# A change to a kernel

A Trainium2 kernel in raw Bass. Each change is traced through the code before it is run; then its result is given, and at the end why.

## The inputs

The reference program's inputs, by name, type and shape:

~~~text
x: float32 [30000, 128]
src: int32 [30000]
dst: int32 [30000]
node_vec1: float32 [30000, 1]
L0_gnn_W_fc: float32 [128, 128]
L0_gnn_gamma: float32 [128]
L0_gnn_beta: float32 [128]
L1_gnn_W1: float32 [256, 128]
L1_gnn_b1: float32 [128]
L1_gnn_W2: float32 [128, 1]
L1_gnn_b2: float32 [1]
L1_gnn_gamma: float32 [128]
L1_gnn_beta: float32 [128]
~~~

## The kernel

This version passes the check below. Lines that stand in the diff are not repeated here, as marked.

~~~python
from contextlib import ExitStack
import concourse.bass as bass
from concourse import mybir
F32 = mybir.dt.float32
BF16 = mybir.dt.bfloat16
I32 = mybir.dt.int32
ALU = mybir.AluOpType
ACT = mybir.ActivationFunctionType
P = 128
EPS = 1e-5
N_CONSTS = 12
BN_STEPS = 7
BANK_PAIR = [0, 2, 4, 6, 2]
ACT_NORM_FROM = 3
BIG = 1.6e38
PEELED = 2
ROWS = 125
TPC = 4
CHUNK = ROWS * TPC
ESLOTS = 3
NPART = 120
TPN = 5
# ... lines 23 to 34 stand in the diff
    N, D = x.shape
    E = src.shape[0]
    assert N == E and D == P and E % (CHUNK * ESLOTS) == 0
    EC = E // CHUNK
    ET = E // ROWS
    PER_PART = N // NPART
    NCH = PER_PART // TPN
    EROWS = E // NPART
    HALVES = EROWS // ROWS
    assert HALVES == 2 and NCH % NSLOTS == 0 and PER_PART * NPART == N
    keep_dram = nc.dram_tensor("keep_scratch", (E,), BF16, kind="Internal").ap()
    gate_dram = nc.dram_tensor("gate_scratch", (E,), BF16, kind="Internal").ap()
    hout_dram = nc.dram_tensor("hout_scratch", (N, D), F32, kind="Internal").ap()
    x1_dram = nc.dram_tensor("x1_scratch", (N, D), F32, kind="Internal").ap()
    agg_dram = nc.dram_tensor("agg_scratch", (N, D), F32, kind="Internal").ap()
    def node_chunk(table, c):
        return table.rearrange("(p j) f -> p j f", p=NPART)[:, bass.ds(c * TPN, TPN), :]
    with ExitStack() as ctx:
        def sb(name, shape, dt=F32):
            return ctx.enter_context(nc.sbuf_tensor(name, shape, dt))
        def sem(name):
# ... lines 56 to 63 stand in the diff
            at, views = 0, []
            for n in sizes:
                views.append(arena[:, at:at + n])
                at += n
            assert at <= ARENA, at
            return views
        SRC, DST, END = range(3)
        idx_all = sb("idx_all", [P, EC + ESLOTS, 3, TPC], I32)
        idx_now = sb("idx_now", [P, ESLOTS, 3, TPC], I32)
        ident = sb("ident", [P, P])
        w_fc_sb = sb("w_fc_sb", [P, P])
        w_fcT = sb("w_fcT", [P, P])
        w1_sb = sb("w1_sb", [P, 2, P])
        w2_col = sb("w2_col", [P, 1])
# ... lines 78 to 96 stand in the diff
        rows_y = [v.rearrange("p (t f) -> p t f", f=D) for v in V[6:9]]
        xsT, xdT, zsT, e_t, delta = V[9:14]
        gmax = V[14:17]
        c_t, ex_t = V[17:19]
        den, num, y_t = V[19:22], V[22:25], V[25]
        hid, att_w = V[12], V[13]
        msg = V[17]
        aggT = V[19:22]
# ... lines 105 to 120 stand in the diff
        shifted = sem("shifted")
        ident_zero = sem("ident_zero")
        ident_ready = sem("ident_ready")
        small = sem("small")
        tables = sem("tables")
        idx_turned = sem("idx_turned")
# ... lines 127 to 133 stand in the diff
                gathered=sems(f"gathered{n}_", ESLOTS), gates=sems(f"gates{n}_", ESLOTS),
                scattered=sems(f"scattered{n}_", ESLOTS), staged=sem(f"staged{n}"),
                turned=sem(f"turned{n}"), copied=sem(f"copied{n}"), product=sem(f"product{n}"),
                zs_copied=sem(f"zs_copied{n}"), weight=sem(f"weight{n}"), y_turned=sem(f"y_turned{n}"),
                y_rows=sem(f"y_rows{n}"), y_ready=sem(f"y_ready{n}"), logit=sem(f"logit{n}"))
        L0, L1 = edge_sems(0), edge_sems(1)
        e_ready, carry_ready, gmax_ready, delta_ready = (sem(s) for s in ("e_ready", "carry_ready", "gmax_ready", "delta_ready"))
        act_step, exps_ready, w_ready, den_ready, num_ready = (sem(s) for s in ("act_step", "exps_ready", "w_ready", "den_ready", "num_ready"))
        rec_ready, ln_small = sem("rec_ready"), sem("ln_small")
        msg_ready = sem("msg_ready")
# ... lines 144 to 157 stand in the diff
            loads = [(src_i, src.rearrange("(p j) -> p j", p=NPART)),
                     (dst_i, dst.rearrange("(p j) -> p j", p=NPART)),
                     (w_fc_sb[:, :], w_fc), (w1_sb[:, :, :], w1.rearrange("(a k) h -> k a h", a=2)),
                     (w2_col[:, :], w2), (b1_col, col(b1)), (b2_col, b2.partition_broadcast(P)),
                     (g0_col, col(gamma0)), (be0_col, col(beta0)),
                     (g1_row[:, :], gamma1.partition_broadcast(NPART)),
                     (be1_row[:, :], beta1.partition_broadcast(NPART)),
                     (snorm_sb[:, :], snorm.rearrange("(p j) o -> p (j o)", p=NPART))]
            assert len(loads) == N_CONSTS
            for to, fr in loads:
                sp.dma_start(to, fr).then_inc(consts, 16)
            sp.wait_ge(minus_one, 1)
            last = (NPART - 1) * EROWS
            sp.dma_start(nxt_i[0:NPART - 1, :], dst[1:last + 1].rearrange("(p j) -> p j", j=EROWS)).then_inc(shifted, 16)
            sp.dma_start(nxt_i[NPART - 1:NPART, 0:EROWS - 1], dst[last + 1:E].rearrange("(p j) -> p j", p=1)).then_inc(shifted, 16)
            sp.dma_start(prv_i[0:1, 1:EROWS], dst[0:EROWS - 1].rearrange("(p j) -> p j", p=1)).then_inc(shifted, 16)
            sp.dma_start(prv_i[1:NPART, :], dst[EROWS - 1:E - 1].rearrange("(p j) -> p j", j=EROWS)).then_inc(shifted, 16)
# ... lines 175 to 219 stand in the diff
        def _(pool):
            pool.memset(nxt_i, -1)
            pool.memset(prv_i, -1).then_inc(minus_one, 1)
            pool.memset(zeros, 0.0).then_inc(zeros_ready, 1)
            pool.memset(ident[:, :], 0.0).then_inc(ident_zero, 1)
            pool.wait_ge(ident_zero, 1)
            pool.affine_select(out=ident[:, :], in_=ident[:, :], compare_op=ALU.not_equal, fill=1.0, base=0,
                               pattern=[[-1, P]], channel_multiplier=1).then_inc(ident_ready, 1)
            def gather(L, table, k, u, i):
                if later(k, ESLOTS):
                    pool.wait_ge(L["turned"], k - ESLOTS + 1)
                    pool.nop(nofuse=True)
                if later(k, 2 * ESLOTS):
                    pool.wait_ge(L["scattered"][u], (i - 1) * 16 * TPC)
                pool.tensor_copy(idx_now[0:ROWS, u, :, :],
                                 idx_all[0:ROWS, bass.ds(k, 1), :, :].rearrange("r o n t -> r (o n) t")).then_inc(L["staged"], 1)
                pool.wait_ge(L["staged"], k + 1)
                pool.nop(nofuse=True)
                for t in range(TPC):
                    for n, rows in ((SRC, rows_s), (DST, rows_d)):
                        pool.indirect_dma_start(
                            out=rows[u][0:ROWS, t, :], out_offset=None, in_=table,
                            in_offset=bass.IndirectOffsetOnAxis(ap=idx_now[0:ROWS, u, n, t:t + 1], axis=0),
                        ).then_inc(L["gathered"][u], 16)
            def scatter(L, table, k, u):
                pool.wait_ge(L["y_rows"], k + 1)
                pool.nop(nofuse=True)
                for t in range(TPC):
                    pool.indirect_dma_start(
# ... lines 249 to 257 stand in the diff
                    for u in range(ESLOTS):
                        gather(L, table, i * ESLOTS + u, u, i)
                        scatter(L, result, i * ESLOTS + u - ESLOTS, u)
                for u in range(ESLOTS):
                    pool.wait_ge(L["scattered"][u], (EC // ESLOTS - 1) * 16 * TPC)
                    pool.tensor_copy(idx_now[0:ROWS, u, END, :], idx_all[0:ROWS, EC + u, END, :]).then_inc(L["staged"], 1)
                    pool.wait_ge(L["staged"], EC + u + 1)
# ... lines 265 to 274 stand in the diff
            pe.wait_ge(consts, 16 * N_CONSTS)
            pe.wait_ge(tables, 3)
            for n, tab in enumerate((src_f, dst_f, end_f)):
                for h in range(HALVES):
                    mm = pe.transpose(banks[n][0:ROWS, h * NPART:(h + 1) * NPART],
                                      tab[:, h * ROWS:(h + 1) * ROWS], ident[0:NPART, 0:NPART])
                mm.then_inc(idx_turned, 1)
            pe.transpose(banks[3][:, 0:P], w_fc_sb[:, :], ident[:, :]).then_inc(idx_turned, 1)
            def turn(L, k, u, i):
                pe.wait_ge(L["gathered"][u], (i + 1) * 32 * TPC)
                if later(k, 1):
                    pe.wait_ge(L["copied"], k)
                for bank, rows in ((0, rows_s), (1, rows_d)):
                    for t in range(TPC):
                        mm = pe.transpose(banks[bank][:, t * ROWS:(t + 1) * ROWS], rows[u][0:ROWS, t, :], ident[0:ROWS, 0:ROWS])
                mm.then_inc(L["turned"], 1)
            def turn_back(L, k, ys):
                pe.wait_ge(L["y_ready"], k + 1)
                if later(k, 1):
                    pe.wait_ge(L["y_rows"], k)
                for t in range(TPC):
                    mm = pe.transpose(banks[4][0:ROWS, t * D:(t + 1) * D], ys[:, t * ROWS:(t + 1) * ROWS], ident[:, :])
                mm.then_inc(L["y_turned"], 1)
            def step0(k, u, i):
                turn(L0, k, u, i)
                pe.wait_ge(L0["copied"], k + 1)
                if later(k, 1):
                    pe.wait_ge(L0["zs_copied"], k)
                    pe.wait_ge(e_ready, k)
                pe.matmul(banks[2][:, 0:CHUNK], w_fcT[:, :], xsT, start=True, stop=True)
                pe.matmul(banks[3][:, 0:CHUNK], w_fcT[:, :], xdT, start=True, stop=True).then_inc(L0["product"], 1)
# ... lines 306 to 328 stand in the diff
                if later(k, 1):
                    pe.wait_ge(L1["zs_copied"], k)
                pe.matmul(banks[2][:, 0:CHUNK], w1_sb[:, 0, :], xsT, start=True, stop=False)
                pe.matmul(banks[2][:, 0:CHUNK], w1_sb[:, 1, :], xdT, start=False, stop=True).then_inc(L1["product"], 1)
                if later(k, 1):
                    turn_back(L1, k - 1, aggT[(u - 1) % ESLOTS])
                pe.wait_ge(L1["zs_copied"], k + 1)
# ... lines 336 to 346 stand in the diff
                    act.wait_ge(free, k + 1 - lag)
                act.copy(xsT, banks[0][:, 0:CHUNK])
                act.copy(xdT, banks[1][:, 0:CHUNK]).then_inc(L["copied"], 1)
            def copy_rows(L, k, u, i):
                act.wait_ge(L["y_turned"], k + 1)
                if later(k, ESLOTS):
                    act.wait_ge(L["scattered"][u], i * 16 * TPC)
                act.copy(rows_y[u][0:ROWS], banks[4][0:ROWS, :].rearrange("p (t f) -> p t f", f=D)).then_inc(L["y_rows"], 1)
            def step0(k, u, i):
                copy_in(L0, k, L0["product"], 1)
                act.wait_ge(L0["product"], k + 1)
                if later(k, 1):
                    act.wait_ge(w_ready, k)
                act.copy(zsT, banks[2][:, 0:CHUNK]).then_inc(L0["zs_copied"], 1)
                if later(k, 1):
                    copy_rows(L0, k - 1, (u - 1) % ESLOTS, i if u else i - 1)
                act.wait_ge(delta_ready, k + 1)
                if later(k, 1):
                    act.wait_ge(num_ready, k)
                act.activation(c_t, delta, ACT.Relu).then_inc(act_step, 1)
                act.activation(ex_t, delta, ACT.Relu, scale=-1.0).then_inc(act_step, 1)
# ... lines 368 to 395 stand in the diff
                copy_in(L1, k, msg_ready, 1)
                act.wait_ge(L1["product"], k + 1)
                if later(k, 1):
                    act.wait_ge(L1["logit"], k)
                act.activation(hid, banks[2][:, 0:CHUNK], ACT.Relu, bias=b1_col).then_inc(L1["zs_copied"], 1)
                if later(k, 1):
                    copy_rows(L1, k - 1, (u - 1) % ESLOTS, i if u else i - 1)
                act.wait_ge(L1["logit"], k + 1)
                if later(k, 1):
# ... lines 405 to 420 stand in the diff
            dve.memset(eps_col, EPS)
            dve.memset(eps_n[:, :], EPS)
            dve.wait_ge(consts, 16 * N_CONSTS)
            dve.wait_ge(shifted, 64)
            dve.tensor_copy(src_f, src_i).then_inc(tables, 1)
            dve.tensor_copy(dst_f, dst_i).then_inc(tables, 1)
            dve.tensor_tensor(same_f, dst_i, nxt_i, ALU.is_equal).then_inc(small, 1)
            dve.wait_ge(small, 1)
            dve.wait_ge(tables, 2)
            dve.scalar_tensor_tensor(out=end_f, in0=same_f, scalar=float(N), in1=dst_f, op0=ALU.mult, op1=ALU.add).then_inc(tables, 1)
            dve.tensor_tensor(keep_b, dst_i, prv_i, ALU.is_equal).then_inc(tables, 1)
            dve.tensor_scalar(gate_b, same_f, 2 * BIG, -BIG, ALU.mult, ALU.add).then_inc(tables, 1)
            dve.tensor_copy(w2_wide[:, :], w2_col[:, 0:1].to_broadcast([P, P])).then_inc(tables, 1)
            for n, first in ((SRC, 0), (DST, 0), (END, ESLOTS)):
                dve.wait_ge(idx_turned, n + 1)
                for h in range(HALVES):
                    last = dve.tensor_copy(idx_all[0:ROWS, first:first + EC, n, h::HALVES],
                                           banks[n][0:ROWS, h * NPART:(h + 1) * NPART].rearrange("r (k t) -> r k t", k=EC))
                last.then_inc(idx_ready, 1)
            dve.wait_ge(idx_turned, 4)
            dve.tensor_copy(w_fcT[:, :], banks[3][:, 0:P]).then_inc(idx_ready, 1)
            dve.wait_ge(gates_stored, 32)
            dve.wait_ge(idx_ready, 4)
            dve.memset(gmax[0][:, 0:1], -BIG).then_inc(carry_ready, 1)
            def step0(k, u, i):
                dve.wait_ge(L0["zs_copied"], k + 1)
                dve.tensor_tensor(e_t, banks[3][:, 0:CHUNK], zsT, ALU.mult).then_inc(e_ready, 1)
                prev = gmax[(u - 1) % ESLOTS]
                first = not later(k, 1)
                if not first:
                    dve.wait_ge(gmax_ready, k)
                    dve.tensor_copy(gmax[u][:, 0:1], prev[:, CHUNK:CHUNK + 1]).then_inc(carry_ready, 1)
                dve.wait_ge(e_ready, k + 1)
                dve.wait_ge(L0["gates"][u], loads_done(i))
                dve.tensor_tensor_scan(gmax[u][:, 1:CHUNK + 1], e_t, gate_t[u][:, 0:CHUNK],
                                       -BIG if first else prev[:, CHUNK:CHUNK + 1], ALU.max, ALU.min).then_inc(gmax_ready, 1)
                dve.wait_ge(carry_ready, k + 1)
                dve.wait_ge(gmax_ready, k + 1)
                dve.tensor_tensor(delta, e_t, gmax[u][:, 0:CHUNK], ALU.subtract).then_inc(delta_ready, 1)
                dve.wait_ge(exps_ready, k + 1)
                d, dp = den[u], den[(u - 1) % ESLOTS]
                q, qp = num[u], num[(u - 1) % ESLOTS]
                dve.tensor_tensor(e_t, ex_t, zsT, ALU.mult).then_inc(w_ready, 1)
                dve.tensor_tensor_scan(d, c_t, ex_t, 0.0 if first else dp[:, CHUNK - 1:CHUNK], ALU.mult, ALU.add).then_inc(den_ready, 1)
                dve.wait_ge(w_ready, k + 1)
                dve.tensor_tensor_scan(q, c_t, e_t, 0.0 if first else qp[:, CHUNK - 1:CHUNK], ALU.mult, ALU.add).then_inc(num_ready, 1)
                dve.wait_ge(den_ready, k + 1)
                dve.wait_ge(num_ready, k + 1)
                if later(k, 1):
                    dve.wait_ge(L0["y_turned"], k)
# ... lines 471 to 477 stand in the diff
                dve.bn_stats(st0[:, bass.ds(2 * c, 1), :].rearrange("p o s -> p (o s)"), banks[pair][:, 0:3 * NPART])
                dve.bn_stats(st0[:, bass.ds(2 * c + 1, 1), :].rearrange("p o s -> p (o s)"), banks[pair + 1][:, 0:2 * NPART]).then_inc(stats0, 1)
            def scale_rows(c, u, i):
# ... lines 481 to 491 stand in the diff
            dve.wait_ge(bn_sqrt, 1)
            dve.reciprocal(rs_col, sd_col).then_inc(bn_step, 1)
            dve.wait_ge(bn_step, 2)
            dve.tensor_tensor(a_col, g0_col, rs_col, ALU.mult).then_inc(bn_step, 1)
            dve.wait_ge(bn_step, 3)
            dve.tensor_tensor(ma_col, mv0[:, 0:1], a_col, ALU.mult).then_inc(bn_step, 1)
# ... lines 498 to 532 stand in the diff
            dve.tensor_tensor(m_d, me, mo, ALU.subtract).then_inc(ln_small, 1)
            dve.tensor_tensor(v_s, qe, qo, ALU.add).then_inc(ln_small, 1)
            dve.wait_ge(ln_small, 3)
            dve.tensor_tensor(m_d, m_d, m_d, ALU.mult).then_inc(ln_step, 1)
            dve.tensor_scalar(v_s, v_s, 1.0 / D, None, ALU.mult).then_inc(ln_step, 1)
            dve.wait_ge(ln_step, 2)
            dve.scalar_tensor_tensor(out=v_q, in0=m_d, scalar=0.25, in1=v_s, op0=ALU.mult, op1=ALU.add).then_inc(ln_step, 1)
            dve.wait_ge(ln_sqrt, 1)
            dve.reciprocal(rstd1, v_s).then_inc(ln_step, 1)
            dve.wait_ge(ln_step, 4)
            dve.scalar_tensor_tensor(out=mb1, in0=m_s, scalar=-0.5, in1=rstd1, op0=ALU.mult, op1=ALU.mult).then_inc(ln_step, 1)
# ... lines 544 to 550 stand in the diff
                dve.wait_ge(L1["weight"], k + 1)
                if later(k, 1):
                    dve.wait_ge(L1["y_ready"], k)
                dve.tensor_tensor(msg, att_w, xsT, ALU.mult).then_inc(msg_ready, 1)
                dve.wait_ge(msg_ready, k + 1)
                dve.wait_ge(L1["gates"][u], loads_done(i))
                if later(k, ESLOTS):
# ... lines 558 to 604 stand in the diff
    import numpy as _np
    import concourse.bacc as _bacc
    from concourse import mybir as _mybir
    from concourse.bass_utils import run_bass_kernel_spmd as _run
    nc = _bacc.Bacc("TRN2", target_bir_lowering=False, num_devices=1)
    arrays, args = {}, []
    for name in _INS:
        a = _np.ascontiguousarray(inputs[name])
        arrays[f"in_{name}"] = a
        args.append(nc.dram_tensor(f"in_{name}", a.shape, _mybir.dt.from_np(a.dtype), kind="ExternalInput").ap())
    out = nc.dram_tensor("out_0", inputs["x"].shape, _mybir.dt.float32, kind="ExternalOutput").ap()
    gnn_two_layers(nc, *args, out)
    r = _run(nc, [arrays], core_ids=[0])
    return r.results[0]["out_0"]
~~~

## The check

Each version is built for the chip and then run in the instruction-level simulator with its race detector on. The run must end, and the outputs must be finite and agree with the reference within bounds. A version can fail by a data race, a semaphore race, a deadlock, NaN or inf, wrong values, a read of memory that it has not written, or a refusal by the build. The simulator fills memory that was never written with NaN and refuses most reads of bytes that still belong to an earlier tile.

## Change 1, to the kernel above

~~~diff
--- before.py
+++ after.py
@@ -23,12 +23,18 @@
 NSLOTS = 5
 def later(k, n):
     return not isinstance(k, int) or k >= n
-def loop_steps(eng, count, slots, step):
+def pipeline(eng, count, slots, *stages):
+    def step(k, u, i):
+        for lag, fn in stages:
+            if later(k, lag) and (not isinstance(k, int) or k - lag < count):
+                fn(k - lag, (u - lag) % slots, i + (u - lag) // slots)
     for k in range(PEELED * slots):
         step(k, k % slots, k // slots)
     with eng.Fori(PEELED, count // slots) as i:
         for u in range(slots):
             step(i * slots + u, u, i)
+    for k in range(count, count + max(lag for lag, _ in stages)):
+        step(k, k % slots, k // slots)
 def loads_done(i):
     return 16 * (i + 1)
 def gnn_two_layers(nc, x, src, dst, snorm, w_fc, gamma0, beta0, w1, b1, w2, b2, gamma1, beta1, out):
@@ -56,8 +62,16 @@
             return ctx.enter_context(nc.semaphore(name))
         def sems(name, n):
             return [sem(f"{name}{i}") for i in range(n)]
-        banks = [ctx.enter_context(nc.psum_tensor(f"bank{i}", [P, 512], F32)) for i in range(8)]
-        nodes = sb("nodes", [NPART, PER_PART, D])
+        psum = ctx.enter_context(nc.psum_tensor("psum", [P, 8 * 512], F32))
+        banks = [psum[:, 512 * i:512 * (i + 1)] for i in range(8)]
+        CW = TPN * D
+        node_table = sb("node_table", [P, NCH * CW])
+        def node_cols(c):
+            return node_table[:, bass.ds(c * CW, TPN * NPART)]
+        def node_rows(c):
+            return node_table[0:NPART, bass.ds(c * CW, CW)].rearrange("p (j f) -> p j f", f=D)
+        def node_row(c, j):
+            return node_table[0:NPART, bass.ds(c * CW + j * D, D)]
         ARENA = 16400
         arena = sb("arena", [P, ARENA])
         def carve(sizes):
@@ -78,19 +92,17 @@
         w2_wide = sb("w2_wide", [P, P])
         cols = sb("cols", [P, 16])
         b1_col, b2_col, g0_col, be0_col = (cols[:, i:i + 1] for i in range(4))
-        eps_col, sd_col, rs_col, a_col, ma_col, b_col = (cols[:, i:i + 1] for i in range(4, 10))
-        mv0 = cols[:, 10:12]
+        eps_col, sd_col, rs_col, a_col, ma_col, b_col, na_col, nb_col = (cols[:, i:i + 1] for i in range(4, 12))
+        mv0 = cols[:, 12:14]
         g1_row = sb("g1_row", [NPART, D])
         be1_row = sb("be1_row", [NPART, D])
-        a_row = sb("a_row", [NPART, D])
-        b_row = sb("b_row", [NPART, D])
         snorm_sb = sb("snorm_sb", [NPART, PER_PART])
         A = carve([EROWS] * 9)
         src_i, dst_i, nxt_i, prv_i = (a[0:NPART].bitcast(I32) for a in A[0:4])
         src_f, dst_f, same_f, end_f = (a[0:NPART] for a in A[4:8])
         bf = A[8][0:NPART].bitcast(BF16)
         keep_b, gate_b = bf[:, 0:EROWS], bf[:, EROWS:2 * EROWS]
-        ZER = 640
+        ZER = max(TPN, TPC) * D
         V = carve([TPC * D] * 9 + [CHUNK] * 5 + [CHUNK + 1] * 3 + [CHUNK] * 9 + [CHUNK // 2] * 3 + [ZER])
         rows_s = [v.rearrange("p (t f) -> p t f", f=D) for v in V[0:3]]
         rows_d = [v.rearrange("p (t f) -> p t f", f=D) for v in V[3:6]]
@@ -105,16 +117,16 @@
         gate_t = [v.bitcast(BF16) for v in V[26:29]]
         zeros = V[29]
         NV = carve([TPN * D] * (4 * NSLOTS) + [PER_PART * 6] + [PER_PART] * 6)
+        relu_c, exp_c = ([v[:, 0:TPN * NPART] for v in NV[NSLOTS * i:NSLOTS * (i + 1)]] for i in (1, 2))
         nview = [v[0:NPART].rearrange("p (j f) -> p j f", f=D) for v in NV[0:4 * NSLOTS]]
         nx, nv, ne, no = (nview[NSLOTS * i:NSLOTS * (i + 1)] for i in range(4))
         st1 = NV[20][0:NPART].rearrange("p (j s) -> p j s", s=6)
         m_s, m_d, v_s, v_q, rstd1, mb1 = (v[0:NPART] for v in NV[21:27])
-        a_wide = sb("a_wide", [P, NPART])[:, :]
-        b_wide = sb("b_wide", [P, NPART])[:, :]
         st0 = sb("st0", [P, 2 * NCH, 6])
+        st3 = sb("st3", [NPART, NSLOTS, TPN, 6])
         st2 = sb("st2", [NPART, NSLOTS, TPN, 6])
-        mv2 = sb("mv2", [NPART, NSLOTS, TPN, 2])
-        rs2 = sb("rs2", [NPART, NSLOTS, TPN])
+        mvA, mvB = (sb(n, [NPART, NSLOTS, TPN, 2]) for n in ("mvA", "mvB"))
+        rsA, mbA, rsB, mbB = (sb(n, [NPART, NSLOTS, TPN]) for n in ("rsA", "mbA", "rsB", "mbB"))
         eps_n = sb("eps_n", [NPART, 1])
         consts = sem("consts")
         minus_one = sem("minus_one")
@@ -127,7 +139,8 @@
         idx_ready = sem("idx_ready")
         gates_stored = sem("gates_stored")
         zeros_ready = sem("zeros_ready")
-        zeroed = sem("zeroed")
+        hout_zeroed = sem("hout_zeroed")
+        agg_zeroed = sem("agg_zeroed")
         block = ctx.enter_context(nc.Block())
         def edge_sems(n):
             return dict(
@@ -144,14 +157,15 @@
         hout_loaded = sems("hout_loaded", NSLOTS)
         kept = sem("kept")
         scaled, node_turned, stats0 = sem("scaled"), sem("node_turned"), sem("stats0")
-        bn_step, bn_sqrt, ab_turned, ab_ready = sem("bn_step"), sem("bn_sqrt"), sem("ab_turned"), sem("ab_ready")
+        bn_step, bn_sqrt = sem("bn_step"), sem("bn_sqrt")
         x_loaded = sems("x_loaded", NSLOTS)
-        va_ready, v_ready, neg_ready, elu_ready, t_ready, s_ready = (sem(s) for s in ("va_ready", "v_ready", "neg_ready", "elu_ready", "t_ready", "s_ready"))
+        neg_ready, pos_ready, exp_ready, elu_ready, elu_turned, s_ready = (
+            sem(s) for s in ("neg_ready", "pos_ready", "exp_ready", "elu_ready", "elu_turned", "s_ready"))
         stats1, ln_step, ln_sqrt, norm_dve, norm_act = (sem(s) for s in ("stats1", "ln_step", "ln_sqrt", "norm_dve", "norm_act"))
         x1_stored = sem("x1_stored")
         agg_loaded = sems("agg_loaded", NSLOTS)
         out_stored = sems("out_stored", NSLOTS)
-        n2 = {s: sem("n2_" + s) for s in ("att", "st", "mv", "sd", "rs", "xb", "t", "s", "stb", "mvb", "sdb", "rsb", "out")}
+        n2 = {s: sem("n2_" + s) for s in ("att", "xb", "t", "s", "stA", "mvA", "sdA", "rsA", "mbA", "normA", "stB", "mvB", "sdB", "rsB", "mbB", "normB")}
         @block.sync
         def _(sp):
             col = lambda v: v.rearrange("(p o) -> p o", o=1)
@@ -175,45 +189,45 @@
             sp.wait_ge(tables, 6)
             sp.dma_start(keep_dram.rearrange("(p j) -> p j", p=NPART), keep_b).then_inc(gates_stored, 16)
             sp.dma_start(gate_dram.rearrange("(p j) -> p j", p=NPART), gate_b).then_inc(gates_stored, 16)
-            sp.wait_ge(zeros_ready, 1)
-            def zero_rows(c):
-                sp.dma_start(node_chunk(hout_dram, c), zeros[0:NPART].rearrange("p (j f) -> p j f", f=D)).then_inc(zeroed, 16)
-                sp.dma_start(node_chunk(agg_dram, c), zeros[0:NPART].rearrange("p (j f) -> p j f", f=D)).then_inc(zeroed, 16)
-            with sp.Fori(0, NCH) as c:
-                zero_rows(c)
             sp.wait_ge(gates_stored, 32)
-            def gate_load(L, table, used):
+            def gate_load(L, table, used, zero=None):
                 def step(k, u, i):
                     if later(k, ESLOTS):
                         sp.wait_ge(used, k - ESLOTS + 1)
                     sp.dma_start(gate_t[u][:, 0:CHUNK], table[bass.ds(k * CHUNK, CHUNK)].partition_broadcast(P)).then_inc(L["gates"][u], 16)
+                    if zero is not None:
+                        sp.dma_start(zero[bass.ds(k * CHUNK, CHUNK), :].rearrange("(p t) f -> p t f", t=TPC),
+                                     zeros[0:ROWS, 0:TPC * D].rearrange("p (t f) -> p t f", f=D)).then_inc(agg_zeroed, 16)
                 return step
-            loop_steps(sp, EC, ESLOTS, gate_load(L0, gate_dram, gmax_ready))
+            pipeline(sp, EC, ESLOTS, (0, gate_load(L0, gate_dram, gmax_ready, agg_dram)))
             for u in range(ESLOTS):
                 sp.wait_ge(L0["scattered"][u], 16 * TPC * (EC // ESLOTS))
             def hout_load(c, u, i):
                 if later(c, NSLOTS):
                     sp.wait_ge(scaled, c - NSLOTS + 1)
                 sp.dma_start(nx[u], node_chunk(hout_dram, c)).then_inc(hout_loaded[u], 16)
-            loop_steps(sp, NCH, NSLOTS, hout_load)
+            pipeline(sp, NCH, NSLOTS, (0, hout_load))
             def x_load(c, u, i):
                 if later(c, NSLOTS):
                     sp.wait_ge(s_ready, c - NSLOTS + 1)
                 sp.dma_start(nx[u], node_chunk(x, c)).then_inc(x_loaded[u], 16)
             sp.wait_ge(scaled, NCH)
-            loop_steps(sp, NCH, NSLOTS, x_load)
+            pipeline(sp, NCH, NSLOTS, (0, x_load))
             with sp.Fori(0, NCH) as c:
                 sp.wait_ge(norm_dve, c + 1)
                 sp.wait_ge(norm_act, c + 1)
-                sp.dma_start(node_chunk(x1_dram, c), nodes[:, bass.ds(c * TPN, TPN), :]).then_inc(x1_stored, 16)
-            loop_steps(sp, EC, ESLOTS, gate_load(L1, keep_dram, L1["y_ready"]))
+                sp.dma_start(node_chunk(x1_dram, c), node_rows(c)).then_inc(x1_stored, 16)
+            pipeline(sp, EC, ESLOTS, (0, gate_load(L1, keep_dram, L1["y_ready"])))
             for u in range(ESLOTS):
                 sp.wait_ge(L1["scattered"][u], 16 * TPC * (EC // ESLOTS))
             def agg_load(c, u, i):
                 if later(c, NSLOTS):
-                    sp.wait_ge(n2["t"], c - NSLOTS + 1)
+                    sp.wait_ge(n2["normA"], c - NSLOTS + 1)
                 sp.dma_start(nx[u], node_chunk(agg_dram, c)).then_inc(agg_loaded[u], 16)
-            loop_steps(sp, NCH, NSLOTS, agg_load)
+            def out_store(c, u, i):
+                sp.wait_ge(n2["normB"], c + 1)
+                sp.dma_start(node_chunk(out, c), no[u]).then_inc(out_stored[u], 16)
+            pipeline(sp, NCH, NSLOTS, (0, agg_load), (4, out_store))
             for u in range(NSLOTS):
                 sp.wait_ge(out_stored[u], 16 * (NCH // NSLOTS))
         @block.gpsimd
@@ -249,9 +263,11 @@
                         out=table, out_offset=bass.IndirectOffsetOnAxis(ap=idx_now[0:ROWS, u, END, t:t + 1], axis=0),
                         in_=rows_y[u][0:ROWS, t, :], in_offset=None, bounds_check=N - 1, oob_is_err=False,
                     ).then_inc(L["scattered"][u], 16)
-            def edge_pass(L, table, result):
+            def edge_pass(L, table, result, zeroed, chunks):
                 for k in range(PEELED * ESLOTS):
                     gather(L, table, k, k % ESLOTS, k // ESLOTS)
+                    if k == ESLOTS:
+                        pool.wait_ge(zeroed, 16 * chunks)
                     if k >= ESLOTS:
                         scatter(L, result, k - ESLOTS, k % ESLOTS)
                 with pool.Fori(PEELED, EC // ESLOTS) as i:
@@ -265,10 +281,16 @@
                     scatter(L, result, EC - ESLOTS + u, u)
             pool.wait_ge(idx_ready, 3)
             pool.wait_ge(gates_stored, 32)
-            pool.wait_ge(zeroed, 32 * NCH)
-            edge_pass(L0, x, hout_dram)
+            edge_pass(L0, x, hout_dram, hout_zeroed, NCH)
             pool.wait_ge(x1_stored, 16 * NCH)
-            edge_pass(L1, x1_dram, agg_dram)
+            edge_pass(L1, x1_dram, agg_dram, agg_zeroed, EC)
+            def add_rows(c, u, i):
+                pool.wait_ge(agg_loaded[u], loads_done(i))
+                pool.tensor_tensor(nx[u], nx[u], node_rows(c), ALU.add).then_inc(n2["att"], 1)
+                if later(c, NSLOTS):
+                    pool.wait_ge(n2["mvB"], c - NSLOTS + 1)
+                pool.tensor_tensor(ne[u], node_rows(c), be1_row[:, :].unsqueeze(1).to_broadcast([NPART, TPN, D]), ALU.add).then_inc(n2["xb"], 1)
+            pipeline(pool, NCH, NSLOTS, (0, add_rows))
         @block.tensor
         def _(pe):
             pe.wait_ge(ident_ready, 1)
@@ -306,23 +328,30 @@
                 if later(k, 1):
                     turn_back(L0, k - 1, y_t)
             pe.wait_ge(idx_ready, 4)
-            loop_steps(pe, EC, ESLOTS, step0)
+            pipeline(pe, EC, ESLOTS, (0, step0))
             turn_back(L0, EC - 1, y_t)
             def turn_nodes(c, u, i):
                 pe.wait_ge(scaled, c + 1)
                 if later(c, 2):
                     pe.wait_ge(stats0, c - 1)
+                    pe.wait_ge(kept, c - 1)
                 pair = BANK_PAIR[u]
                 for j in range(TPN):
                     mm = pe.transpose(banks[pair + j // 3][:, (j % 3) * NPART:(j % 3 + 1) * NPART],
                                       nv[u][:, j, :], ident[0:NPART, 0:NPART])
                 mm.then_inc(node_turned, 1)
             pe.wait_ge(L0["y_rows"], EC)
-            loop_steps(pe, NCH, NSLOTS, turn_nodes)
-            pe.wait_ge(bn_step, BN_STEPS)
-            for bank, c in ((4, a_wide), (5, b_wide)):
-                mm = pe.matmul(banks[bank][0:NPART, 0:D], c, ident[:, :], start=True, stop=True)
-            mm.then_inc(ab_turned, 1)
+            pipeline(pe, NCH, NSLOTS, (0, turn_nodes))
+            def turn_elu(c, u, i):
+                pe.wait_ge(elu_ready, c + 1)
+                if later(c, 2):
+                    pe.wait_ge(s_ready, c - 1)
+                pair = BANK_PAIR[u]
+                for j in range(TPN):
+                    mm = pe.transpose(psum[0:NPART, pair * 512 + j * D:pair * 512 + (j + 1) * D],
+                                      relu_c[u][:, j * NPART:(j + 1) * NPART], ident[:, :])
+                mm.then_inc(elu_turned, 1)
+            pipeline(pe, NCH, NSLOTS, (0, turn_elu))
             def step1(k, u, i):
                 turn(L1, k, u, i)
                 pe.wait_ge(L1["copied"], k + 1)
@@ -336,11 +365,14 @@
                 if later(k, 1):
                     pe.wait_ge(L1["weight"], k)
                 pe.matmul(banks[3][:, 0:CHUNK], w2_wide[:, :], hid, start=True, stop=True).then_inc(L1["logit"], 1)
-            pe.wait_ge(ab_ready, 2)
-            loop_steps(pe, EC, ESLOTS, step1)
+            pe.wait_ge(s_ready, NCH)
+            pipeline(pe, EC, ESLOTS, (0, step1))
             turn_back(L1, EC - 1, aggT[(EC - 1) % ESLOTS])
         @block.scalar
         def _(act):
+            act.wait_ge(zeros_ready, 1)
+            with act.Fori(0, NCH) as c:
+                act.dma_start(node_chunk(hout_dram, c), zeros[0:NPART, 0:CW].rearrange("p (j f) -> p j f", f=D)).then_inc(hout_zeroed, 16)
             def copy_in(L, k, free, lag):
                 act.wait_ge(L["turned"], k + 1)
                 if later(k, lag):
@@ -368,28 +400,31 @@
                 act.wait_ge(act_step, 2 * k + 2)
                 act.activation(c_t, c_t, ACT.Exp, scale=-1.0)
                 act.activation(ex_t, ex_t, ACT.Exp, scale=-1.0).then_inc(exps_ready, 1)
-            loop_steps(act, EC, ESLOTS, step0)
+            pipeline(act, EC, ESLOTS, (0, step0))
             copy_rows(L0, EC - 1, (EC - 1) % ESLOTS, EC // ESLOTS - 1)
-            def keep_rows(c, u, i):
-                act.wait_ge(scaled, c + 1)
-                act.copy(nodes[:, bass.ds(c * TPN, TPN), :], nv[u]).then_inc(kept, 1)
-            loop_steps(act, NCH, NSLOTS, keep_rows)
+            def keep_cols(c, u, i):
+                act.wait_ge(node_turned, c + 1)
+                pair = BANK_PAIR[u]
+                act.copy(node_table[:, bass.ds(c * CW, 3 * NPART)], banks[pair][:, 0:3 * NPART])
+                act.copy(node_table[:, bass.ds(c * CW + 3 * NPART, 2 * NPART)], banks[pair + 1][:, 0:2 * NPART]).then_inc(kept, 1)
+            pipeline(act, NCH, NSLOTS, (0, keep_cols))
             act.wait_ge(bn_step, 1)
             act.activation(sd_col, mv0[:, 1:2], ACT.Sqrt, bias=eps_col).then_inc(bn_sqrt, 1)
+            act.wait_ge(bn_step, BN_STEPS)
             def elu(c, u, i):
-                act.wait_ge(v_ready, c + 1)
-                if later(c, NSLOTS):
-                    act.wait_ge(t_ready, c - NSLOTS + 1)
-                act.activation(ne[u], nv[u], ACT.Relu, scale=-1.0).then_inc(neg_ready, 1)
+                if later(c, NSLOTS):
+                    act.wait_ge(elu_turned, c - NSLOTS + 1)
+                act.activation(exp_c[u], node_cols(c), ACT.Relu, scale=na_col, bias=nb_col).then_inc(neg_ready, 1)
+                act.activation(relu_c[u], node_cols(c), ACT.Relu, scale=a_col, bias=b_col).then_inc(pos_ready, 1)
                 act.wait_ge(neg_ready, c + 1)
-                act.activation(ne[u], ne[u], ACT.Exp, scale=-1.0).then_inc(elu_ready, 1)
-            loop_steps(act, NCH, NSLOTS, elu)
+                act.activation(exp_c[u], exp_c[u], ACT.Exp, scale=-1.0).then_inc(exp_ready, 1)
+            pipeline(act, NCH, NSLOTS, (0, elu))
             act.wait_ge(ln_step, 3)
             act.activation(v_s, v_q, ACT.Sqrt, bias=eps_n[:, :]).then_inc(ln_sqrt, 1)
             act.wait_ge(ln_step, 5)
             with act.Fori(0, NCH) as c:
                 for j in range(ACT_NORM_FROM, TPN):
-                    row = nodes[:, bass.ds(c * TPN + j, 1), :].rearrange("p o f -> p (o f)")
+                    row = node_row(c, j)
                     a = act.activation(row, row, ACT.Identity, bias=mb1[:, bass.ds(c * TPN + j, 1)], scale=rstd1[:, bass.ds(c * TPN + j, 1)])
                 a.then_inc(norm_act, 1)
             def step1(k, u, i):
@@ -405,16 +440,29 @@
                     act.wait_ge(msg_ready, k)
                 act.activation(att_w, banks[3][:, 0:CHUNK], ACT.Sigmoid, bias=b2_col).then_inc(L1["weight"], 1)
             act.wait_ge(x1_stored, 16 * NCH)
-            loop_steps(act, EC, ESLOTS, step1)
+            pipeline(act, EC, ESLOTS, (0, step1))
             copy_rows(L1, EC - 1, (EC - 1) % ESLOTS, EC // ESLOTS - 1)
-            def roots(c, u, i):
-                act.wait_ge(n2["mv"], c + 1)
-                act.activation(rs2[:, u, :], mv2[:, u, :, 1:2].rearrange("p j o -> p (j o)"), ACT.Sqrt, bias=eps_n[:, :]).then_inc(n2["sd"], 1)
-                act.wait_ge(n2["mvb"], c + 1)
-                act.activation(rs2[:, u, :], mv2[:, u, :, 1:2].rearrange("p j o -> p (j o)"), ACT.Sqrt, bias=eps_n[:, :]).then_inc(n2["sdb"], 1)
-                act.wait_ge(n2["out"], c + 1)
-                act.dma_start(node_chunk(out, c), no[u]).then_inc(out_stored[u], 16)
-            loop_steps(act, NCH, NSLOTS, roots)
+            def root(mv, rs, ready, done):
+                def stage(c, u, i):
+                    act.wait_ge(ready, c + 1)
+                    act.activation(rs[:, u, :], mv[:, u, :, 1:2].rearrange("p j o -> p (j o)"), ACT.Sqrt, bias=eps_n[:, :]).then_inc(done, 1)
+                return stage
+            def norm_a(c, u, i):
+                act.wait_ge(n2["mbA"], c + 1)
+                if later(c, NSLOTS):
+                    act.wait_ge(n2["normB"], c - NSLOTS + 1)
+                for j in range(TPN):
+                    last = act.activation(nv[u][:, j, :], nx[u][:, j, :], ACT.Identity, bias=mbA[:, u, j:j + 1], scale=rsA[:, u, j:j + 1])
+                last.then_inc(n2["normA"], 1)
+            def norm_b(c, u, i):
+                act.wait_ge(n2["mbB"], c + 1)
+                if later(c, NSLOTS):
+                    act.wait_ge(out_stored[u], 16 * i)
+                for j in range(TPN):
+                    last = act.activation(no[u][:, j, :], nv[u][:, j, :], ACT.Identity, bias=mbB[:, u, j:j + 1], scale=rsB[:, u, j:j + 1])
+                last.then_inc(n2["normB"], 1)
+            pipeline(act, NCH, NSLOTS, (0, root(mvA, rsA, n2["mvA"], n2["sdA"])), (1, norm_a),
+                     (2, root(mvB, rsB, n2["mvB"], n2["sdB"])), (3, norm_b))
         @block.vector
         def _(dve):
             dve.memset(idx_all[:, 0:ESLOTS, END, :], 0)
@@ -471,7 +519,7 @@
                 dve.reciprocal(y_t, d).then_inc(rec_ready, 1)
                 dve.wait_ge(rec_ready, k + 1)
                 dve.tensor_tensor(y_t, q, y_t, ALU.mult).then_inc(L0["y_ready"], 1)
-            loop_steps(dve, EC, ESLOTS, step0)
+            pipeline(dve, EC, ESLOTS, (0, step0))
             def stats(c, u):
                 dve.wait_ge(node_turned, c + 1)
                 pair = BANK_PAIR[u]
@@ -481,11 +529,10 @@
                 dve.wait_ge(hout_loaded[u], loads_done(i))
                 if later(c, NSLOTS):
                     dve.wait_ge(node_turned, c - NSLOTS + 1)
-                    dve.wait_ge(kept, c - NSLOTS + 1)
                 dve.tensor_tensor(nv[u], nx[u], snorm_sb[:, bass.ds(c * TPN, TPN)].unsqueeze(2).to_broadcast([NPART, TPN, D]), ALU.mult).then_inc(scaled, 1)
                 if later(c, 1):
                     stats(c - 1, (u - 1) % NSLOTS)
-            loop_steps(dve, NCH, NSLOTS, scale_rows)
+            pipeline(dve, NCH, NSLOTS, (0, scale_rows))
             stats(NCH - 1, NSLOTS - 1)
             dve.wait_ge(stats0, NCH)
             dve.bn_aggr(mv0, st0[:, :, :].rearrange("p c s -> p (c s)")).then_inc(bn_step, 1)
@@ -498,35 +545,23 @@
             dve.wait_ge(bn_step, 4)
             dve.tensor_tensor(b_col, be0_col, ma_col, ALU.subtract).then_inc(bn_step, 1)
             dve.wait_ge(bn_step, 5)
-            dve.tensor_copy(a_wide, a_col.to_broadcast([P, NPART])).then_inc(bn_step, 1)
+            dve.tensor_scalar(na_col, a_col, -1.0, None, ALU.mult).then_inc(bn_step, 1)
+            dve.tensor_scalar(nb_col, b_col, -1.0, None, ALU.mult).then_inc(bn_step, 1)
             dve.wait_ge(kept, NCH)
-            dve.wait_ge(node_turned, NCH)
-            dve.tensor_copy(b_wide, b_col.to_broadcast([P, NPART])).then_inc(bn_step, 1)
-            dve.wait_ge(ab_turned, 1)
-            dve.tensor_copy(a_row[:, :], banks[4][0:NPART, 0:D]).then_inc(ab_ready, 1)
-            dve.tensor_copy(b_row[:, :], banks[5][0:NPART, 0:D]).then_inc(ab_ready, 1)
-            dve.wait_ge(ab_ready, 2)
+            def add_exp(c, u, i):
+                dve.wait_ge(exp_ready, c + 1)
+                dve.tensor_tensor(relu_c[u], relu_c[u], exp_c[u], ALU.add).then_inc(elu_ready, 1)
             def finish_rows(c, u, i):
-                rows = nodes[:, bass.ds(c * TPN, TPN), :]
-                dve.wait_ge(elu_ready, c + 1)
+                dve.wait_ge(elu_turned, c + 1)
                 dve.wait_ge(x_loaded[u], loads_done(i))
-                dve.scalar_tensor_tensor(out=nx[u], in0=ne[u], scalar=-1.0, in1=nx[u], op0=ALU.add, op1=ALU.add).then_inc(t_ready, 1)
-                dve.wait_ge(t_ready, c + 1)
-                dve.scalar_tensor_tensor(out=rows, in0=nv[u], scalar=0.0, in1=nx[u], op0=ALU.max, op1=ALU.add).then_inc(s_ready, 1)
+                pair = BANK_PAIR[u]
+                dve.scalar_tensor_tensor(out=node_rows(c), in0=psum[0:NPART, pair * 512:pair * 512 + CW].rearrange("p (j f) -> p j f", f=D),
+                                         scalar=-1.0, in1=nx[u], op0=ALU.add, op1=ALU.add).then_inc(s_ready, 1)
                 dve.wait_ge(s_ready, c + 1)
                 for j in range(TPN):
-                    last = dve.bn_stats(st1[:, bass.ds(c * TPN + j, 1), :].rearrange("p o s -> p (o s)"),
-                                        nodes[:, bass.ds(c * TPN + j, 1), :].rearrange("p o f -> p (o f)"))
+                    last = dve.bn_stats(st1[:, bass.ds(c * TPN + j, 1), :].rearrange("p o s -> p (o s)"), node_row(c, j))
                 last.then_inc(stats1, 1)
-            def affine_rows(c, u, i):
-                rows = nodes[:, bass.ds(c * TPN, TPN), :]
-                dve.tensor_tensor(nv[u], rows, a_row[:, :].unsqueeze(1).to_broadcast([NPART, TPN, D]), ALU.mult).then_inc(va_ready, 1)
-                dve.wait_ge(va_ready, c + 1)
-                dve.tensor_tensor(nv[u], nv[u], b_row[:, :].unsqueeze(1).to_broadcast([NPART, TPN, D]), ALU.add).then_inc(v_ready, 1)
-                if later(c, 1):
-                    finish_rows(c - 1, (u - 1) % NSLOTS, i if u else i - 1)
-            loop_steps(dve, NCH, NSLOTS, affine_rows)
-            finish_rows(NCH - 1, NSLOTS - 1, NCH // NSLOTS - 1)
+            pipeline(dve, NCH, NSLOTS, (0, add_exp), (1, finish_rows))
             dve.wait_ge(stats1, NCH)
             me, qe, mo, qo = (st1[:, :, i] for i in (1, 2, 4, 5))
             dve.tensor_tensor(m_s, me, mo, ALU.add).then_inc(ln_small, 1)
@@ -544,7 +579,7 @@
             dve.wait_ge(ln_step, 5)
             with dve.Fori(0, NCH) as c:
                 for j in range(ACT_NORM_FROM):
-                    row = nodes[:, bass.ds(c * TPN + j, 1), :].rearrange("p o f -> p (o f)")
+                    row = node_row(c, j)
                     a = dve.tensor_scalar(row, row, rstd1[:, bass.ds(c * TPN + j, 1)], mb1[:, bass.ds(c * TPN + j, 1)], ALU.mult, ALU.add)
                 a.then_inc(norm_dve, 1)
             def step1(k, u, i):
@@ -558,47 +593,37 @@
                     dve.wait_ge(L1["y_turned"], k - ESLOTS + 1)
                 dve.tensor_tensor_scan(aggT[u], gate_t[u][:, 0:CHUNK], msg,
                                        0.0 if not later(k, 1) else aggT[(u - 1) % ESLOTS][:, CHUNK - 1:CHUNK], ALU.mult, ALU.add).then_inc(L1["y_ready"], 1)
-            loop_steps(dve, EC, ESLOTS, step1)
-            def row_stats(c, u, src_rows, st_sem, mv_sem):
+            pipeline(dve, EC, ESLOTS, (0, step1))
+            def row_stats(rows, st, mv, c, u, st_sem, mv_sem):
                 for j in range(TPN):
-                    last = dve.bn_stats(st2[:, u, j, :], src_rows[:, j, :])
+                    last = dve.bn_stats(st[:, u, j, :], rows[:, j, :])
                 last.then_inc(st_sem, 1)
                 dve.wait_ge(st_sem, c + 1)
                 dve.nop(nofuse=True)
                 for j in range(TPN):
-                    last = dve.bn_aggr(mv2[:, u, j, :], st2[:, u, j, :])
+                    last = dve.bn_aggr(mv[:, u, j, :], st[:, u, j, :])
                 last.then_inc(mv_sem, 1)
-            def norm_rows(c, u, i):
-                rows = nodes[:, bass.ds(c * TPN, TPN), :]
-                dve.wait_ge(agg_loaded[u], loads_done(i))
-                dve.tensor_tensor(nx[u], nx[u], rows, ALU.add).then_inc(n2["att"], 1)
-                dve.tensor_tensor(ne[u], rows, be1_row[:, :].unsqueeze(1).to_broadcast([NPART, TPN, D]), ALU.add).then_inc(n2["xb"], 1)
+            def stats_a(c, u, i):
                 dve.wait_ge(n2["att"], c + 1)
-                row_stats(c, u, nx[u], n2["st"], n2["mv"])
-                dve.wait_ge(n2["mv"], c + 1)
-                for j in range(TPN):
-                    last = dve.scalar_tensor_tensor(out=nv[u][:, j, :], in0=nx[u][:, j, :], scalar=mv2[:, u, j, 0:1], in1=g1_row[:, :], op0=ALU.subtract, op1=ALU.mult)
-                last.then_inc(n2["t"], 1)
-                dve.wait_ge(n2["sd"], c + 1)
-                dve.reciprocal(rs2[:, u, :], rs2[:, u, :]).then_inc(n2["rs"], 1)
-                dve.wait_ge(n2["rs"], c + 1)
+                row_stats(nx[u], st2, mvA, c, u, n2["stA"], n2["mvA"])
+            def scale_shift(mv, rs, mb, sd_sem, rs_sem, mb_sem):
+                def stage(c, u, i):
+                    dve.wait_ge(sd_sem, c + 1)
+                    dve.reciprocal(rs[:, u, :], rs[:, u, :]).then_inc(rs_sem, 1)
+                    dve.wait_ge(rs_sem, c + 1)
+                    dve.scalar_tensor_tensor(out=mb[:, u, :], in0=mv[:, u, :, 0:1].rearrange("p j o -> p (j o)"), scalar=-1.0,
+                                             in1=rs[:, u, :], op0=ALU.mult, op1=ALU.mult).then_inc(mb_sem, 1)
+                return stage
+            def stats_b(c, u, i):
+                dve.wait_ge(n2["normA"], c + 1)
+                dve.tensor_tensor(nv[u], nv[u], g1_row[:, :].unsqueeze(1).to_broadcast([NPART, TPN, D]), ALU.mult).then_inc(n2["t"], 1)
+                dve.wait_ge(n2["xb"], c + 1)
                 dve.wait_ge(n2["t"], c + 1)
-                dve.wait_ge(n2["xb"], c + 1)
-                for j in range(TPN):
-                    last = dve.scalar_tensor_tensor(out=nv[u][:, j, :], in0=nv[u][:, j, :], scalar=rs2[:, u, j:j + 1], in1=ne[u][:, j, :], op0=ALU.mult, op1=ALU.add)
-                last.then_inc(n2["s"], 1)
+                dve.tensor_tensor(nv[u], nv[u], ne[u], ALU.add).then_inc(n2["s"], 1)
                 dve.wait_ge(n2["s"], c + 1)
-                row_stats(c, u, nv[u], n2["stb"], n2["mvb"])
-                dve.wait_ge(n2["mvb"], c + 1)
-                dve.wait_ge(n2["sdb"], c + 1)
-                dve.reciprocal(rs2[:, u, :], rs2[:, u, :]).then_inc(n2["rsb"], 1)
-                dve.wait_ge(n2["rsb"], c + 1)
-                if later(c, NSLOTS):
-                    dve.wait_ge(out_stored[u], 16 * i)
-                for j in range(TPN):
-                    last = dve.tensor_scalar(no[u][:, j, :], nv[u][:, j, :], mv2[:, u, j, 0:1], rs2[:, u, j:j + 1], ALU.subtract, ALU.mult)
-                last.then_inc(n2["out"], 1)
-            loop_steps(dve, NCH, NSLOTS, norm_rows)
+                row_stats(nv[u], st3, mvB, c, u, n2["stB"], n2["mvB"])
+            pipeline(dve, NCH, NSLOTS, (0, stats_a), (1, scale_shift(mvA, rsA, mbA, n2["sdA"], n2["rsA"], n2["mbA"])),
+                     (2, stats_b), (3, scale_shift(mvB, rsB, mbB, n2["sdB"], n2["rsB"], n2["mbB"])))
 _INS = ["x", "src", "dst", "node_vec1", "L0_gnn_W_fc", "L0_gnn_gamma", "L0_gnn_beta", "L1_gnn_W1", "L1_gnn_b1",
         "L1_gnn_W2", "L1_gnn_b2", "L1_gnn_gamma", "L1_gnn_beta"]
 def kernel(**inputs):
~~~

### Trace

1. Hunks in order.
- `pipeline` replaces `loop_steps`, adding lagged stages and a tail.
- One `psum` tensor [128, 4096] replaces eight bank tensors. `nodes` becomes `node_table` [128, 32000], with views by column and by row.
- Column constants are added (`na_col`, `nb_col`, `mv0` moved). `a_row`, `b_row`, `a_wide` and `b_wide` go; `ZER` is computed.
- `relu_c` and `exp_c` view NV[5:10] and NV[10:15]. `st3`, `mvA/B`, `rsA/B` and `mbA/B` are new.
- Semaphores: `zeroed` splits into `hout_zeroed` and `agg_zeroed`; there are new elu and n2 names.
- SP: the zeroing loop and its `zeros_ready` wait go, agg zeroing moves into `gate_load`, and `out_store` is added.
- Pool: a late wait on zeroing, and `add_rows`.
- PE: `turn_nodes` also waits on `kept`; `turn_elu` is new.
- ACT: hout zeroing, `keep_cols`, column ELU, second norm split into stages.
- DVE: `add_exp`, `finish_rows`, `stats_a`, `stats_b`, `scale_shift`.

2. Numbers. HALVES = 2 gives EROWS = 250 and E = N = 30000. EC = 60, PER_PART = 250, NCH = 50, CW = 640. Arena V sums to 4608+2500+1503+4500+750+640 = 14501, and NV to 12800+1500+1500 = 15800; both are under 16400. `node_table` has the bytes per partition of the old `nodes`, and the other tensors roughly cancel.

3. `pipeline`. For NCH, k runs 0..9 peeled, then i = 2..9 covers 10..49, then the tail 50..50+lag-1. At k=0 a lag-4 stage is skipped; at k=4 it gets c=0, u=0, i=0. At k=10, lag 4 gives slot (0-4)%5 = 1 and i-1 = 1, so c=6, which is right. In the tail at k=53, lag 4 gives c=49, u=4, i=9. For a symbolic k the smallest c is 6, so `later(c, NSLOTS)` being true is right.

4. Who writes `zeros` before the moved agg zeroing reads it? The writer is `pool.memset(zeros, 0.0).then_inc(zeros_ready, 1)`. The old SP code had `sp.wait_ge(zeros_ready, 1)`, and it is removed. The only remaining wait is `act.wait_ge(zeros_ready, 1)`, on another queue. SP's new DMA reads `zeros[0:ROWS, 0:TPC * D]`.

5. Could SP be ordered through another chain? SP waits for `minus_one` 1, `tables` 6 and `gates_stored` 32. `minus_one` is raised by the Pool memset before the `zeros` one, so it says nothing of `zeros`. `gates_stored` is raised by SP's own DMAs.
`tables` comes from six DVE instructions: `src_f`, `dst_f`, `end_f`, `keep_b`, `gate_b`, `w2_wide`. Before them DVE waits only on `consts`, `shifted`, `small` and `tables`. `shifted` comes from SP DMAs that need only `minus_one`. No wait on the ident or zeros semaphores lies on that path.

6. By trip: k=0,1,2 have `later(k, ESLOTS)` false, so SP issues the gate load and then the zero DMA with no further wait. At k=3, `gmax_ready` ≥ 1 does bring in PE's `ident_ready`, raised after the zeros memset on Pool, so later trips are ordered. The first three zero DMAs read `zeros` with nothing ordering them after the memset. In practice the memset probably lands far earlier, so the values would be zero, but the pair is unordered. This is a data race on printed lines; the SP program is printed whole from its loads on.

7. The far end of `zeros`: it occupies floats 13861..14500, and `st1` is 12800..14299, so the late `bn_stats` writes in `finish_rows` land on it. `agg_zeroed` is awaited only by Pool after `x1_stored`, which follows `st1`. DVE does wait on `hout_loaded`, raised by later SP DMAs. The DMA page lets a later descriptor's completion on the same engine and queue imply an earlier one's reads; 125 rows use 5 engines and 120 use 15, the lowest-numbered ones, so hardware probably orders these reads. No semaphore does. This is a second, weaker suspicion.

8. PSUM in the first norm. `keep_cols` has `act.wait_ge(node_turned, c + 1)` and copies `banks[pair]`; `stats` has `dve.wait_ge(node_turned, c + 1)` and runs `bn_stats` on the same `banks[pair]`. Nothing orders ACT against DVE. The Trainium skill's PSUM page says two engines on the same bank and quadrant collide, reads against reads included. The old `keep_rows` read SBUF, so this pair is new: another bank conflict, whether or not the simulator counts read pairs.

9. PE reuse of those banks: `turn_nodes(c)` waits for `stats0` and `kept` ≥ c-1, so chunk c-2 is evacuated. Pairs are [0,2,4,6,2]; slot 4 reuses slot 1's banks three chunks on and slot 1 reuses slot 4's two on. Both are covered.

10. `turn_elu`: outputs at pair*512 + j*128, where j=0..3 fill one bank and j=4 starts the next, so no transpose crosses a bank. `finish_rows` reads 640 floats over two banks; the advanced-details page allows a multi-bank read. The `s_ready` ≥ c-1 wait covers reuse. BN_STEPS: 1, 2, 3, 4, 5, then `na_col` 6 and `nb_col` 7; the count agrees.

11. `add_exp` waits only for `exp_ready`, though `relu_c` raises `pos_ready`. The relu instruction precedes the exp on ACT, whose queue is strict FIFO, so the later completion covers it. The row write over `node_cols(c)` follows `elu_turned`, hence both ACT reads. The formula relu(v)+exp(-relu(-v))-1+x is ELU plus the residual.

12. Second norm, middle trip k=20: ACT runs rootA(20), norm_a(19), rootB(18), norm_b(17). DVE runs stats_a(20), shift A(19), stats_b(18), shift B(17). rootB(18) needs normA(18), raised at ACT step 19. norm_b(17) needs `out_stored` of chunk 12, which SP stores at its step 16. There is no cycle. `add_rows` uses SBUF operands only, legal on Pool.

13. Weighing: scatters wait for `hout_zeroed` 800 and `agg_zeroed` 960, so DRAM zeroing is sound. The first fault met is the SP DMA reading `zeros` for k=0..2 without `zeros_ready`, unordered by any semaphore on every schedule. The ACT/DVE read of one bank follows, then the `st1` overlap. All are of the same kind, so the forecast is a reported data race.

Verdict before the run: it fails with a data race (chance of passing: 10 in 100).

### Result

The version failed with a data race.

~~~text
RaceCondition: Single-core race (core 0)
READ(arena) without proper synchronization with prior op WRITE(arena) which is Pool instruction #7, but this READ is only synchronized with Pool instructions through #6. The current op is SDMA packets on HWDGE queue of SP (qSPDynamicHW) engines 0,1,2,3,4 (#19 on engine 0).
Prior Instruction I-516 :  PL Memset out=[dt.float32@arena_set+13861:[[16400, 128], [1, 640]]] mode=Const constant=0  update:S[zeros_ready]++1
Current Instruction I-74 :  SP DMACopy out=[dt.float32@agg_scratch_set:[[512, 125], [1, 512]]] in=[dt.float32@arena_set+13861:[[16400, 125], [1, 512]]] queue=qSPDynamicHW mode=Copy oob_is_err=True cce_op=AluOpType.bypass single_packet=False ant_dge_precooked=True  update:S[agg_zeroed]+=16
~~~

## Trying a fix

Steps 4 and 6 found this fault: I-74, SP's DMA #19 reading `arena` at 13861, is ordered only through Pool #6, while the `zeros` memset is Pool #7. SP itself must wait for `zeros_ready`, once before its pipeline; the ACT zeroing already waits.

~~~diff
--- before.py
+++ after.py
@@ -200,4 +200,5 @@
                                      zeros[0:ROWS, 0:TPC * D].rearrange("p (t f) -> p t f", f=D)).then_inc(agg_zeroed, 16)
                 return step
+            sp.wait_ge(zeros_ready, 1)
             pipeline(sp, EC, ESLOTS, (0, gate_load(L0, gate_dram, gmax_ready, agg_dram)))
             for u in range(ESLOTS):
~~~

The wait puts every read of `zeros` on SP's queue after the memset, which Pool runs without waiting for SP, so no cycle arises. Later `st1` writes follow `hout_loaded`, whose DMAs share the rings of engines 0 to 4, so those reads should be ordered. The main remaining risk is the bank that ACT and DVE both read after `node_turned`, should the check count read pairs. Chance of passing: 77 in 100.

The patched version failed with a data race.

~~~text
PsumBankConflict: PSUM bank conflict (core 0): Activation READ(psum) and the earlier DVE READ(psum) both use PSUM bank 0, partitions 0-31, and nothing orders them: the earlier instruction is DVE instruction #560 and engine Activation is only synchronized with DVE instructions through #558. Two engines may not access one 2048-byte PSUM bank within the same 32-partition quadrant at the same time, reads included and whether or not their bytes overlap (here partitions 0-127 on DVE and 0-127 on Activation): the bank is one single-ported RAM per partition and the hardware does not arbitrate. On trn2 the NEFF runs to completion and NRT reports TRAINIUM_NC_ERROR_TYPE_PSUM_COLLISION (NRT_EXEC_COMPLETED_WITH_ERR, code 1004), a colliding read can return corrupted data and a colliding Activation or DVE write is mostly dropped; measured for every pairing of a PE write, an Activation read or write and a DVE read or write in one block, clean across quadrants and across banks. Order the two with a semaphore wait, or put them on different banks. (neuron-cc's scheduler fences such pairs, in a pass con
~~~

### A second try, on top of the first

The run shows that the `zeros` race is gone and that it hid a second fault, the one step 8 found. The message, cut at its end, names an Activation read and DVE instruction #560, also a read, both on bank 0, partitions 0-31, while Activation is synchronized with DVE only through #558. `keep_cols` and `stats` each wait for `node_turned` at c + 1 and then read `banks[pair]` and `banks[pair + 1]`; slot 0 gives banks 0 and 1. The change set this off by turning the SBUF copy of `keep_rows` into a PSUM copy. A repair that leaves both reads on these banks must order the two readers for every chunk. The second `bn_stats` of `stats` already raises `stats0`, so ACT can wait for it at c + 1; making DVE wait for `kept` would serve too, but would hold up the engine that also scales the rows.

~~~diff
--- before.py
+++ after.py
@@ -405,4 +405,5 @@
             copy_rows(L0, EC - 1, (EC - 1) % ESLOTS, EC // ESLOTS - 1)
             def keep_cols(c, u, i):
+                act.wait_ge(stats0, c + 1)
                 act.wait_ge(node_turned, c + 1)
                 pair = BANK_PAIR[u]
~~~

Both `bn_stats` reads of chunk c now finish before either ACT copy. The next writer of a pair comes at least two chunks later, behind `kept`. No cycle arises: `stats(c)` needs only `node_turned` and `hout_loaded`, and DVE waits for `kept` only after the last `stats`. The ELU banks are handed over through `elu_turned` and `s_ready`. The remaining risk is a later fault, such as the `st1` writes over `zeros` or an error in the second norm. Chance of passing: 82 in 100.

The patched version passed the check.

The pass confirms that the two added waits, `zeros_ready` on SP and `stats0` in `keep_cols`, remove both reported faults; the patched version was not run on a chip. Each wait cures its fault. The second gives up the overlap of ACT's two copies with DVE's `bn_stats` on one chunk's banks, and keeps the rest of the change. Only the first was run without the other, so the `stats0` wait was not tested alone.

## Why change 1 failed

Two rules decide the case, both from the Trainium skill. Its architecture overview says that engines run independently and synchronize only through semaphores. Its PSUM page forbids two engines on one bank and quadrant at the same time, two reads included.

Before the change, SP's own `zeros_ready` wait stood ahead of `zero_rows`, and `keep_rows` read `nv[u]` in SBUF, so DVE alone read the transposed banks. A chip has the same missing orders: a late memset would put stale bytes into `agg_dram`, though that it lands late is unlikely, and not run.

The trace in hindsight. The forecast was right. Steps 4 to 6 decided the first run. Step 6's "probably lands far earlier" is a guess about timing.

Step 8 was left open by the first result, and the second run confirmed it: read pairs count. By the PSUM page those reads can collide on a chip (not run). In the patched version ACT reads a chunk's banks only after DVE has.

Step 7's overlap of `zeros` (13861 to 14500) with `st1` (12800 to 14299) stays in the patched version, but the suspicion falls away. SP's zero DMAs use engines 0 to 4, and `hout_load` later uses those same rings. Within one ring a later packet's write comes after an earlier packet's read, and DVE waits for the full `hout_loaded` count before it writes `st1`. Step 7 names this chain but takes it for a mere probability; its "No semaphore does" is wrong, since the full `hout_loaded` count carries that order, and step 13 wrongly lists the overlap among the faults.

To carry over. When a DMA moves to another place or queue and its old block is removed, list each wait that went with the block and check that the DMA is still issued after the write that fills its source, by a wait on the new issuing queue or by a chain of waits that reaches it, above all on the first trips, before any slot-reuse wait applies. When a copy's source moves from SBUF to PSUM, also check which other engine reads or writes that bank in the same 32-partition quadrants, and that a semaphore orders the two.
